# A change to a kernel

A Trainium2 kernel in raw Bass. Each change is traced through the code before it is run; then its result is given, and at the end why.

## The inputs

From the reference program:

~~~python
kernel_name = 'mk_conv_attn_hybrid_d2_conv_nchw384_r2_262ab9'
~~~

The reference program's inputs, by name, type and shape:

~~~text
x: float32 [32, 192, 32, 32]
L0_conv_w_qkv: float32 [576, 192]
L0_conv_b_qkv: float32 [576]
L0_conv_temperature: float32 [8, 1, 1]
L0_conv_w_proj: float32 [192, 192]
L0_conv_b_proj: float32 [192]
L1_attn_Wq: float32 [192, 192]
L1_attn_Wk: float32 [192, 192]
L1_attn_Wv: float32 [192, 192]
L1_ffn_W1: float32 [768, 192]
L1_ffn_b1: float32 [768]
L1_ffn_W2: float32 [192, 768]
L1_ffn_b2: float32 [192]
~~~

## The kernel

This version passes the check below. Parts that the changes do not touch are left out, as marked.

~~~python
from contextlib import ExitStack
import numpy as np
import concourse.bass as bass
from concourse import mybir
F32 = mybir.dt.float32
F16 = mybir.dt.float16
BF16 = mybir.dt.bfloat16
ALU = mybir.AluOpType
ACT = mybir.ActivationFunctionType
AX = mybir.AxisListType
RMAX = bass.bass_isa.ReduceOp.max
RADD = bass.bass_isa.ReduceOp.add
P = 128
# ... lines 14 to 16 left out
TT = NTOK // P
# ... lines 18 to 23 left out
NGROUPS = 5
LN_EPS = 1e-5
Q_EPS = 1e-5
QB = 128.0
NORM_EPS2 = 1e-24
# ... lines 29 to 38 stand in the diff
    return out
BLOCKS = make_blocks()
assert len(BLOCKS) == TICKS
SETS = [(grp, j) for grp in range(3) for j in range(4 if grp == 0 else 8)]
SET_OF = [SETS.index((b[0], b[3])) for b in BLOCKS]
LAST_OF = [max(i for i, b in enumerate(BLOCKS) if b[0] == grp) for grp in range(3)]
def width(i):
    return 512 - max(0, P * BLOCKS[i][3] - 512 * BLOCKS[i][2])
def set_blocks(k):
    return [i for i in range(TICKS) if SET_OF[i] == k]
# ... lines 49 to 52 left out
SUMMED = [sum(sums_of(k) for k in range(i + 1)) for i in range(TICKS)]
def reader(i):
    grp, h, c, j, hh = BLOCKS[i]
    return BLOCKS.index((grp, h, c, 1, hh)) if j == 0 else i
def before_in_acc(i):
    grp, h, c, j, hh = BLOCKS[i]
# ... lines 59 to 67 left out
MAXES = make_max_blocks()
assert len(MAXES) == TICKS
ROWS = [(0, 0), (0, 1), (1, 1), (1, 0)]
ROWS_DONE = [15, 47, 63, 71]
ROWS_AT = [17, 49, 65, 71]
HEADS = [range(4), range(4, 6)]
ROW_STEPS = [2, 5, 8, 10]
SM_PER = TICKS + len(ROWS)
def sm_of_max(x):
    u, i = divmod(x, TICKS)
    return SM_PER * u + i + len([r for r in ROWS_AT if r < i])
def sm_of_rows(u, k):
# ... lines 80 to 98 stand in the diff
FREES = {"wg0": 2, "wg1": 2, "mt": 2}
LN_PER = 26
XSOFT = 9
FRONT_STEPS = len(STEPS)
NEEDS = {"g0": "xt3", "wg0": "g1", "na": "wg1", "mt": "u", "t0": "mt", "qk0": "z3"}
# ... lines 104 to 106 left out
    i = STEPS.index(step)
    return sum(FREES.get(s, 1) for s in STEPS[i % 2:i + 1:2])
# ... lines 109 to 120 stand in the diff
    assert GS == GROUP and B - NGROUPS * GS == 2
    ctx = ExitStack()
    with ctx:
        def sb(name, shape, dt=F32):
            return ctx.enter_context(nc.sbuf_tensor(name, shape, dt))
        def sem(name):
            return ctx.enter_context(nc.semaphore(name))
        ident = sb("ident", [P, P])
        ident16 = sb("ident16", [P, P], F16)
# ... lines 130 to 135 stand in the diff
        RM2 = [sb(f"RM2_{i}", [P, 4, len(HEADS[i])]) for i in range(2)]
        epst = sb("epst", [P, TT])
# ... lines 138 to 152 left out
        XT = sb("XT", [P, TT, C + 1])
        Z = XT[:, :, 0:C]
# ... lines 155 to 165 left out
        QKH = hi_z[:, :].rearrange("p (a b) -> p a b", a=3)
# ... lines 167 to 175 left out
        QKL = odd[:, 12288:15360].rearrange("p (a b) -> p a b", a=3)
        V1 = odd[:, 15360:18432].bitcast(F32).rearrange("p (a b) -> p a b", a=TT)
        QS, KS, V = [QS0, QS1], [KS0, KS1], [V0, V1]
# ... lines 179 to 184 left out
        ACC = [work[:, 512 * i:512 * i + 512] for i in range(RING, RING + 4)]
# ... lines 186 to 191 left out
        stats = sb("stats", [P, TT, 6])
        mv = sb("mv", [P, TT, 2])
        rstd = sb("rstd", [P, TT])
# ... lines 195 to 214 left out
        S = ctx.enter_context(nc.psum_tensor("S", [P, 2, 1024], F32))
        S4 = ctx.enter_context(nc.psum_tensor("S4", [P, 512], F32))
# ... lines 217 to 219 left out
        SM = [S[:, 0, 0:512], S[:, 0, 512:1024]]
        ST = [S[:, 1, 0:512], S[:, 1, 512:1024], S4[:, :]]
# ... lines 222 to 226 left out
        cst_made = sem("cst_made")
# ... lines 228 to 237 left out
        ln_step = sem("ln_step")
        rstd_made = sem("rstd_made")
# ... lines 240 to 246 stand in the diff
        sm_free = [sem(f"sm_free{i}") for i in range(2)]
        row_step = sem("row_step")
        rows_full = sem("rows_full")
        ring_full = sem("ring_full")
# ... lines 251 to 256 stand in the diff
        ln2_step = sem("ln2_step")
        rstd2_made = sem("rstd2_made")
# ... lines 259 to 285 left out
        LAST = NGROUPS
        def after(g, u, per, n):
            return g * (GS * per) + (u * per + n)
        def wait_freed(e, g, u, step, less=0):
            b = bank_of(step)
            e.wait_ge(front_free[b], after(g, u, FRONT_FREES[b], freed(step) - less))
        def fronts_at(tick, run, parts, first, last):
            for k in range(first, last + 1):
                for name, at in parts:
                    if TICKS * (k - 1) + int(at // 1) == tick and (at < 0 or k < GS + 1):
                        run(name, k)
        def t_of(u):
            return T1[:, u, :, :] if 0 < u < GS else T0[:, :, :]
        def high(t):
            return t.bitcast(BF16).rearrange("p a (b two) -> p a b two", two=2)[:, :, :, 1]
        def spans(images):
            return {"max": TICKS * images + (LEAD if images == GROUP else 0), "front": 7 if images == GROUP else 1}
        def wait_bank(e, g, images, i):
            if i < 3:
                return
            _, kind, n = RINGS[images][i - 3]
# ... lines 307 to 312 stand in the diff
        def entries_at(tick, images, kinds):
            return [(i, kind, n) for i, (e, kind, n) in enumerate(RINGS[images]) if e == tick and kind in kinds]
        def entry_of(images, kind, n):
            return [i for i, (_, k, m) in enumerate(RINGS[images]) if (k, m) == (kind, n)][0]
        def rows_at(x):
            return [(x // TICKS, k) for k in range(4) if x >= 0 and ROWS_AT[k] == x % TICKS]
        def alone(e):
            e.sem_inc(passed, 1)
        block = ctx.enter_context(nc.Block())
        @block.sync
        def _(sp):
            for dst, src in ((WT[0:CH + 1, 0, :], wa), (WT[0:CH, 1, :], wb), (WV[:, :, :], wv), (WPT[:, :, :], wpt),
# ... lines 325 to 331 stand in the diff
            def front(g, u, more):
# ... lines 333 to 344 stand in the diff
                sp.dma_start(out[b].rearrange("(c p) n -> p c n", p=CH)[:, :, 512 * hf:512 * hf + 512],
                             OS[:, s, :, :]).then_inc(stored[s], 16)
            for s in range(4):
                sp.sem_inc(stored[s], 16)
# ... lines 349 to 353 left out
            def group_tail(g):
                with sp.Fori(0, GS // 2) as b2:
                    for s in range(4):
                        store(g * GS + b2 * 2 + s // 2, s, g * (2 * GS) + b2 * 4 + (s + 3))
            groups(sp, body, group_tail)
            front(LAST, 1, False)
            for s in range(4):
                store(GS * LAST + s // 2, s, 2 * GS * LAST + s + 3)
            for s in range(4):
                sp.wait_ge(stored[s], 16 * (B // 2 + 1))
        @block.gpsimd
        def _(pool):
            pool.memset(ident[:, :], 0.0).then_inc(cst_made, 1)
            pool.memset(causal[:, :], 0.0).then_inc(cst_made, 1)
            pool.memset(IADD[:, :, :], 0.0).then_inc(cst_made, 1)
            pool.memset(blockmask[:, :, :], 0.0).then_inc(cst_made, 1)
# ... lines 370 to 379 stand in the diff
                               pattern=[[-1, P]], channel_multiplier=1).then_inc(cst_made, 1)
            pool.affine_select(out=IADD[0:CH, :, :], in_=IADD[0:CH, :, :], compare_op=ALU.not_equal, fill=1.0,
                               base=0, pattern=[[CH, 2], [-1, C]], channel_multiplier=1).then_inc(cst_made, 1)
# ... lines 383 to 398 stand in the diff
            pool.wait_ge(prep, 3)
            pool.partition_all_reduce(amax, sc[:, 33:36], P, RMAX).then_inc(prep_all, 1)
# ... lines 401 to 404 left out
            def front_part(name, g, u):
                if name == "nk":
                    pool.wait_ge(norm2_made, after(g, u, 1, 1))
                    pool.tensor_tensor(NK[:, :], NK[:, :], halfneg[0:CH, 0:4], ALU.pow).then_inc(rnorm_made, 1)
                elif name == "rstd":
                    pool.wait_ge(ln_step, after(g, u, 16, 16))
# ... lines 411 to 422 stand in the diff
                    pool.wait_ge(norm_made, after(g, u, 8, 4 * hf + 4))
# ... lines 424 to 430 stand in the diff
            def presum(g, images, x):
                u, i = divmod(x, TICKS)
                grp, h, c, j, hh = BLOCKS[i]
# ... lines 434 to 436 left out
                pool.wait_ge(exp_made, after(g, 0, TICKS, x + 1))
                if j == (1 if c else 0) and 3 * u + grp:
                    pool.wait_ge(ring_full, after(g, 0, RING_PER, entry_of(images, "s", 3 * u + grp - 1) + 1))
                b = before_in_acc(i) if j else None
                acc, new = ACC[hh][:, 512 - w:512], PX[x % RING][:, 0:w]
                if j == 0:
                    alone(pool)
                    o = pool.tensor_copy(ACC[hh][:, 0:P], PX[x % RING][:, 0:P])
                elif j == 1:
                    o = pool.tensor_tensor(acc, PX[(TICKS * u + b) % RING][:, 512 - w:512], new, ALU.add)
# ... lines 447 to 450 left out
            def attention(g, images, first, last):
                end = spans(images)["front"]
                for e in range(first, last):
                    if 1 <= e <= TICKS * images:
                        presum(g, images, e - 1)
# ... lines 456 to 462 stand in the diff
                    pool.wait_ge(ln2_step, ab * LN_PER + 16)
                    pool.tensor_tensor(rstd[:, :], mv[:, :, 1], epst[:, :], ALU.add).then_inc(rstd2_made, 1)
                    pool.wait_ge(rstd2_made, ab * 2 + 1)
                    pool.tensor_tensor(rstd[:, :], rstd[:, :], halfneg[:, 0:TT], ALU.pow).then_inc(rstd2_made, 1)
                    for hf in range(2):
                        pool.wait_ge(ln2_step, ab * LN_PER + (25 + hf))
                        ts = slice(4 * hf, 4 * hf + 4)
                        pool.tensor_tensor(zcat[:, ts, C:2 * C], Z[:, ts, :], zcat[:, ts, 0:C],
                                           ALU.subtract).then_inc(z2lo_made, 1)
                pool.wait_ge(max1_step, (g + 1) * (GS * MH + 1) + MH)
                alone(pool)
                pool.partition_all_reduce(gam1, run1, P, RMAX).then_inc(gam1_made, 1)
                pool.wait_ge(max2_step, (g + 1) * (GS * 2 + 1))
# ... lines 476 to 487 stand in the diff
                FR = FB[bank_of({"g0a": "g0", "g1a": "g1"}.get(name, name))]
                if name not in ("g0", "g1"):
# ... lines 490 to 493 left out
                    elif u:
# ... lines 495 to 558 left out
                else:
                    k = int(name[1:])
                    for t in range(2):
                        for j in range(3):
                            for w in (W3h, W3l):
                                last = mm(FR[:, C * t:C * t + C], zt[:, j, (2 * k + t) * P:(2 * k + t + 1) * P],
# ... lines 565 to 575 left out
            for name in SLOTS:
                front_part(name, 0, 0)
            def score_block(g, x):
# ... lines 579 to 587 stand in the diff
                       stop=not last)
                if last:
                    o = mm(SM[n % 2][:, w - P:w], identb[:, :], causal[:, :], start=False, stop=True)
                o.then_inc(scores_full, 1)
            def turn_rows(g, u, k):
                hg, c = ROWS[k]
                n, m = sm_of_rows(u, k), 3 * len(HEADS[hg])
                pe.wait_ge(row_step, after(g, u, ROW_STEPS[-1], ROW_STEPS[k]))
                pe.wait_ge(sm_free[n % 2], after(g, 0, SM_PER // 2, n // 2))
                for q in range(4):
                    o = mm(SM[n % 2][0:m, P * q:P * q + P], high(RM[hg][:, :, :])[:, 4 * c + q, :], identb[:, :], start=True,
                           stop=True)
                o.then_inc(rows_full, 1)
            def turned_block(g, images, i, x):
                u, b = divmod(x, TICKS)
                grp, h, c, j, hh = BLOCKS[b]
                w, hg = width(b), h // 4
                n = sm_of_rows(u, ROWS.index((hg, c)))
                pe.wait_ge(sm_free[n % 2], after(g, 0, SM_PER // 2, n // 2 + 1))
                wait_bank(pe, g, images, i)
# ... lines 608 to 613 left out
                o.then_inc(ring_full, 1)
            def weigh(g, u, k):
                grp, j = SETS[k]
                blocks = set_blocks(k)
                pe.wait_ge(exp_made, after(g, u, TICKS, blocks[-1] + 1))
# ... lines 619 to 621 left out
                if j == 0 and 3 * u + grp:
                    pe.wait_ge(oT_made, after(g, u, 3, grp))
                for b in blocks:
                    _, h, c, _, hh = BLOCKS[b]
                    w = width(b)
                    o = mm(OUT[32 * hh:32 * hh + 32, 512 - w:512], V[u % 2][:, j, D * h:D * h + D],
                           PX[(TICKS * u + b) % RING][:, 0:w], start=(j == 0), stop=(j == 4 * c + 3),
                           tile_position=(0, 32 * hh))
                o.then_inc(pv_made, 1)
            def attention(g, images, first, last):
                ends = spans(images)
                for e in range(first, last):
                    for i, _, x in entries_at(e, images, "x"):
                        turned_block(g, images, i, x)
                    x = e + LEAD
                    if x < ends["max"]:
                        score_block(g, x)
                    for u in range(images):
# ... lines 640 to 653 stand in the diff
                                o = tr(ST[i % 3][:, P * q:P * q + P], oT[:, P * q:P * q + P], ident[:, :])
                        o.then_inc(ring_full, 1)
                    fronts_at(e, lambda name, u: front_part(name, g, u), SLOTS.items(), 1, ends["front"])
                    if x < ends["max"]:
                        for u, k in rows_at(x):
                            turn_rows(g, u, k)
            attention(0, GS, -LEAD, 0)
            def ffn1(rhs, bank, i):
                for j in range(3):
                    last = mm(bank, W1b[:, j, P * (i % 6):P * (i % 6) + P], rhs[:, j, :],
                              start=(j == 0), stop=(j == 2))
                return last
            def turn_out(src, hf):
                for c in range(2):
                    for t in range(4):
                        o = 512 * c + P * t
# ... lines 670 to 676 stand in the diff
                for step in ("u", "mt"):
                    wait_freed(pe, g, GS + 1, step)
                for st in stacked:
                    pe.wait_ge(st, nb * (GS * STACKS) + STACKS)
                alone(pe)
# ... lines 682 to 733 left out
                with pe.Fori(0, GS // 2) as b2:
                    ab = pe.snap(g * GS + b2 * 2)
                    for s in range(4):
                        pe.wait_ge(o_step, ab * 4 + (4 * (s // 2) + s % 2 + 3))
                        pe.wait_ge(os_made, ab * 2 + (s + 1))
# ... lines 739 to 745 stand in the diff
                    pe.wait_ge(os_made, 2 * GS * LAST + 2 * u + hf + 1)
                    turn_out(lambda t, c: T1[:, u, 4 * hf + t, CH * c:CH * c + CH], hf).then_inc(ot_full, 1)
        @block.scalar
        def _(act):
            A = nc.scalar.activation
# ... lines 751 to 755 left out
            def front_part(name, g, u):
                f = u % 2
                FR = FB[bank_of(name)] if name in STEPS else None
                if name in ("g0a", "g1a", "na", "rb"):
# ... lines 760 to 766 left out
                if name.startswith("ln_round"):
                    hf = int(name[-1])
                    act.wait_ge(norm_made, after(g, u, 8, 4 * hf + 4))
                    A(zcat[:, 4 * hf:4 * hf + 4, 0:C], Z[:, 4 * hf:4 * hf + 4, :], ACT.Copy).then_inc(round_made, 1)
# ... lines 771 to 803 left out
            order = list(SLOTS.items()) + [(n, SMALL_SLOTS[n]) for n in ("xexp", "ln_round0", "ln_round1")]
            order.sort(key=lambda a: a[1])
            for name, _ in order:
                front_part(name, 0, 0)
            def attention(g, images, first, last):
                ends = spans(images)
                for e in range(first, last):
                    for i, _, x in entries_at(e, images, "x"):
                        w = width(x % TICKS)
                        act.wait_ge(ring_full, after(g, 0, RING_PER, i + 1))
                        if x >= RING:
                            u, b = divmod(x - RING, TICKS)
# ... lines 816 to 821 stand in the diff
                            act.wait_ge(pv_made, after(g, u, len(SETS), SET_OF[LAST_OF[grp]] + 1))
                            if n:
# ... lines 824 to 842 stand in the diff
                        act.wait_ge(z2t_full, ab * 4 + (k + 1))
                        alone(act)
                        zv = ZP[k % 2].bitcast(F16).rearrange("p (j n) -> p j n", j=4)
                        A(Z2[:, b, k // 2, :, 256 * (k % 2):256 * (k % 2) + 256], zv[:, 0:3, :],
                          ACT.Copy).then_inc(z2t_made, 1)
                def abs_y1(ab):
                    for m in range(MH):
                        act.wait_ge(y1_full, ab * MH + (m + 1))
                        act.wait_ge(max1_step, ab * MH + g + (m + 1))
                        A(JUNK[:, m, :], S[:, m % 2, :], ACT.Abs, bias=B1[:, m:m + 1]).then_inc(abs_made, 1)
# ... lines 853 to 859 left out
                with act.Fori(0, GS) as b:
                    ab = act.snap(g * GS + b)
                    for i in range(12):
# ... lines 863 to 865 left out
                        A(H[:, i % MH, :], Y[i % 4], ACT.Gelu, bias=rb1[:, i % MH:i % MH + 1],
                          scale=r1).then_inc(gelu_made, 1)
                        if i % MH == 4:
                            hf = i // MH
                            act.wait_ge(gelu_made, ab * 12 + (MH * hf + 8))
                            alone(act)
                            act.wait_ge(y2_full, ab * 4 + (2 * hf + 2))
                            A(HS[:, hf, 0, 2:4, :], H[:, 2:4, :], ACT.Copy).then_inc(hhi_copied, 1)
# ... lines 874 to 877 left out
                        put_out(s, a2 * 4 + (s + 5))
# ... lines 879 to 885 stand in the diff
        @block.vector
        def _(dve):
# ... lines 888 to 917 left out
            link(v.tensor_scalar(vback, amax[:, 2:3], 1.0 / WTOP, None, ALU.mult))
            for i, w in enumerate(kinds):
                link(v.tensor_scalar(w, w, wscale[:, i:i + 1], None, ALU.mult))
            link(v.tensor_copy(W3h[:, :, :], W3f[:, :, :]))
            link(v.tensor_tensor(W3l[:, :, :], W3f[:, :, :], W3h[:, :, :], ALU.subtract))
            dve.wait_ge(prep_all, 2)
            link(v.tensor_scalar(sum1, sum1, 1.0 / (2 * g1 * C), None, ALU.mult))
            link(v.tensor_scalar(sum2, sum2, 1.0 / (g2 * HID), None, ALU.mult))
            link(v.memset(W1b[:, :, :], 0.0))
            link(v.memset(W2b[:, :, :], 0.0))
            for wf, wc, wbin, gs, means in ((W1f, W1c, W1b, g1, sum1), (W2f, W2c, W2b, g2, sum2)):
                for g in range(NGROUPS):
                    cols = slice(gs * g, gs * g + gs)
                    link(v.tensor_scalar(wc[:, :, cols], wf[:, :, cols], means[:, g:g + 1], None, ALU.is_lt))
# ... lines 932 to 938 stand in the diff
                if part == "stats":
                    for t in tiles:
                        v.bn_stats(stats[:, t, :], src(t)).then_inc(step, 1)
                    for i, t in enumerate(tiles):
                        dve.wait_ge(step, step_base + (2 * tiles[0] + i + 1))
                        alone(dve)
                        v.bn_aggr(mv[:, t, :], stats[:, t, :]).then_inc(step, 1)
                elif part == "norm":
                    dve.wait_ge(rs_sem, rs_value)
                    for t in tiles:
                        v.tensor_scalar(Z[:, t, :], src(t), mv[:, t, 0:1], rstd[:, t:t + 1], ALU.subtract,
                                        ALU.mult).then_inc(step, 1)
                else:
                    dve.wait_ge(step, step_base + 16 + tiles[-1] + 1)
                    ts = slice(tiles[0], tiles[-1] + 1)
                    v.tensor_copy(zcat[:, ts, 0:C], Z[:, ts, :]).then_inc(step, 1)
            def front_part(name, g, u):
# ... lines 956 to 958 left out
                if name in ("wg0", "wg1"):
                    c, m = int(name[2]), CH + 1 - int(name[2])
                    if name == "wg0" and u:
                        for st in stacked:
                            dve.wait_ge(st, after(g, u, STACKS, 0))
                    dve.wait_ge(front_full, after(g, u, FRONT_STEPS, STEPS.index(name) + 1))
                    v.tensor_tensor(PROD[0:m, c, :], FR[0:m, 0:2 * C], WT[0:m, c, :], ALU.mult).then_inc(free, 1)
                elif name == "norms":
                    dve.wait_ge(front_full, after(g, u, FRONT_STEPS, STEPS.index("na") + 1))
                    v.tensor_scalar(NK[:, :], FR[0:CH, C:C + 4], NORM_EPS2, None, ALU.max).then_inc(norm2_made, 1)
                    v.tensor_copy(LOG, FR[0:CH, 256:256 + C].rearrange("p (a b) -> p a b", a=2)).then_inc(free, 1)
                elif name == "rdiag":
                    dve.wait_ge(rnorm_made, after(g, u, 1, 1))
                    v.tensor_tensor(RD[:, :, :], ident[0:CH, 0:CH].unsqueeze(1).broadcast_to([CH, 2, CH]),
                                    NK[:, 2:4].unsqueeze(2).broadcast_to([CH, 2, CH]), ALU.mult).then_inc(xsoft, 1)
                    v.tensor_tensor(rqt, NK[:, 0:2], tempc[:, :], ALU.mult).then_inc(xsoft, 1)
                elif name == "logits":
                    dve.wait_ge(front_full, after(g, u, FRONT_STEPS, STEPS.index("rb") + 1))
                    dve.wait_ge(xsoft, after(g, u, XSOFT, 2))
                    for j in range(2):
                        v.scalar_tensor_tensor(out=LOG[:, j, :], in0=LOG[:, j, :], scalar=rqt[:, j:j + 1],
                                               in1=FR[0:CH, CH * j:CH * j + CH],
                                               op0=ALU.mult, op1=ALU.mult).then_inc(xsoft, 1)
# ... lines 982 to 986 left out
                elif name == "attn":
# ... lines 988 to 990 left out
                    for j in range(2):
                        v.tensor_scalar(ATT[:, j, :], ATT[:, j, :], xrec[:, j:j + 1], None,
                                        ALU.mult).then_inc(xsoft, 1)
                elif name == "mt":
                    dve.wait_ge(front_full, after(g, u, FRONT_STEPS, STEPS.index("mt") + 1))
                    for c in range(2):
                        m = CH + 1 - c
# ... lines 998 to 1008 stand in the diff
                    cols = slice(512 * (i % 2), 512 * (i % 2) + 512)
                    v.scalar_tensor_tensor(out=QKL[:, i // 2, cols], in0=FR, scalar=qkback,
                                           in1=QKH[:, i // 2, cols], op0=ALU.mult,
# ... lines 1012 to 1019 stand in the diff
            later = sorted([(name, at + name.startswith("qk")) for name, at in order], key=lambda a: a[1])
            def max_block(g, x):
                u, i = divmod(x, TICKS)
                h, qt, k0, w, _ = MAXES[i]
                n, hg = sm_of_max(x), h // 4
                dve.wait_ge(scores_full, after(g, 0, TICKS, x + 1))
                if k0:
                    o = RM2[hg][:, qt - 4, h - 4 * hg:h - 4 * hg + 1]
                else:
                    o = RM[hg][:, qt, h - 4 * hg:h - 4 * hg + 1]
                v.tensor_reduce(o, SM[n % 2][:, 0:w], AX.X, ALU.max, negate=True).then_inc(sm_free[n % 2], 1)
            def split_rows(g, u, k):
                hg, c = ROWS[k]
                nh, n = len(HEADS[hg]), sm_of_max(TICKS * u + ROWS_DONE[k])
                r = RM[hg][:, 4 * c:4 * c + 4, :]
                parts = [r[:, :, nh * t:nh * t + nh] for t in range(3)]
                done = after(g, u, ROW_STEPS[-1], ROW_STEPS[k - 1] if k else 0)
                dve.wait_ge(sm_free[n % 2], after(g, 0, SM_PER // 2, n // 2 + 1))
                if c:
                    v.tensor_tensor(parts[0], parts[0], RM2[hg][:, :, :], ALU.min).then_inc(row_step, 1)
                    dve.wait_ge(row_step, done + 1)
                cut = high(RM[hg][:, :, :])[:, 4 * c:4 * c + 4, :]
# ... lines 1042 to 1047 stand in the diff
                return t[:, :, P:C].rearrange("p (c i) e -> p i c e", c=2)
            def add_to_t1(g, images, i, n):
                u, grp = divmod(n, 3)
                dve.wait_ge(ring_full, after(g, 0, RING_PER, i + 1))
                dve.wait_ge(rec_made, after(g, 0, 3, n + 1))
                v.tensor_tensor(fin.rearrange("p (h d) -> p h d", h=16), ST[i % 3].rearrange("p (h d) -> p h d", h=16),
                                rsums[:, :].unsqueeze(2).broadcast_to([P, 16, D]), ALU.mult).then_inc(t1_step, 1)
                dve.wait_ge(t1_step, after(g, 0, 6, 2 * n + 1))
                f = fin.rearrange("p (i e) -> p i e", i=4) if grp < 2 else fin.rearrange("p (i c e) -> p i c e", i=4, c=2)
                v.tensor_tensor(tiles_of(T1[:, u, :, :], grp), f, tiles_of(t_of(u), grp), ALU.add).then_inc(t1_step, 1)
            def attention(g, images, first, last):
# ... lines 1059 to 1078 stand in the diff
                    dve.wait_ge(st, nb * (GS * STACKS) + STACKS)
                def norm2(b, ab, part, tiles):
                    layer_norm(lambda t: T1[:, b, t, :], ln2_step, ab * LN_PER, rstd2_made, ab * 2 + 2, part, tiles)
# ... lines 1082 to 1086 left out
                for part, tiles in (("stats", range(TT)), ("norm", range(TT)), ("round", halves[0]), ("round", halves[1])):
                    norm2(0, g * GS, part, tiles)
                with dve.Fori(0, GS - 1) as b:
                    ab = dve.snap(g * GS + b)
                    b1, ab1 = dve.snap(b + 1), dve.snap(ab + 1)
                    norm2(b1, ab1, "stats", range(TT))
# ... lines 1093 to 1108 left out
                v.tensor_scalar(r1, gr, QB, None, ALU.mult).then_inc(quant1_step, 1)
                dve.wait_ge(quant1_step, q0 + 3)
                v.tensor_scalar(rb1, B1[:, :], r1, None, ALU.mult).then_inc(quant1_step, 1)
                def split_h(ab, hf):
                    for p in range(3):
# ... lines 1114 to 1125 left out
                        v.scalar_tensor_tensor(out=lo, in0=H[:, ms, :], scalar=QB - Q_EPS, in1=hi, op0=ALU.min,
                                               op1=ALU.subtract).then_inc(hlo_made, 1)
# ... lines 1128 to 1161 left out
                v.tensor_scalar(c2, ge2, (QB - Q_EPS) / QB, None, ALU.mult).then_inc(quant2_step, 1)
                v.tensor_scalar(c2n, ge2, -(QB - Q_EPS) / QB, None, ALU.mult).then_inc(quant2_step, 1)
                dve.wait_ge(quant2_step, q0 + 4)
                v.tensor_scalar(r2, gr2, QB, None, ALU.mult).then_inc(quant2_step, 1)
                dve.wait_ge(quant2_step, q0 + 5)
                alone(dve)
                with dve.Fori(0, GS // 2) as b2:
                    for u in range(2):
# ... lines 1170 to 1175 left out
                        for hf in range(2):
                            dve.wait_ge(o_step, ab * 4 + (hf + 1))
# ... lines 1178 to 1184 stand in the diff
    from concourse.bass_utils import run_bass_kernel_spmd as run
    (x, wqkv, bqkv, temp, wp, bp, wq, wk, wv, w1, b1, w2, b2) = [np.asarray(a) for a in (
# ... lines 1187 to 1190 left out
    stack = lambda a: np.concatenate([a, a], 0).reshape(3, P, -1).transpose(1, 0, 2)
# ... lines 1192 to 1214 left out
~~~

## The check

Each version is built for the chip and then run in the instruction-level simulator with its race detector on. The run must end, and the outputs must be finite and agree with the reference within bounds. A version can fail by a data race, a semaphore race, a deadlock, NaN or inf, wrong values, a read of memory that it has not written, or a refusal by the build. The simulator fills memory that was never written with NaN and refuses most reads of bytes that still belong to an earlier tile.

## Change 1, to the kernel above

~~~diff
--- before.py
+++ after.py
@@ -29,10 +29,10 @@
 MASKED = -1e30
 WTOP = 16.0
 TICKS = 72
-LEAD = 40
+LEAD = 37
 RING = 12
 SMALL_CHUNK, LARGE_CHUNK = range(4), range(4, 8)
-STACKS = 8 * 16
+STACKS = 16 * 16
 def make_blocks():
     out = [(c, h, c, j, h) for c in range(2) for j in range(4 * c + 4) for h in range(4)]
     out += [(2, h, c, j, h - 4 + 2 * c) for j in range(8) for c in ((1, 0) if j < 4 else (1,)) for h in (4, 5)]
@@ -80,19 +80,21 @@
     return SM_PER * u + ROWS_AT[k] + 1 + k
 def ring_of(images):
     out = []
-    for e in range(TICKS * images + 8):
+    for e in range(TICKS * images + 10):
         if e < TICKS * images:
             out.append((e, "x", e))
         for u in range(images):
             for grp in range(3):
                 if e == TICKS * u + LAST_OF[grp] + 5:
                     out.append((e, "s", 3 * u + grp))
-                if e == TICKS * u + LAST_OF[grp] + 7:
+                if e == TICKS * u + LAST_OF[grp] + 6:
+                    out.append((e, "e", 3 * u + grp))
+                if e == TICKS * u + LAST_OF[grp] + 8:
                     out.append((e, "b", 3 * u + grp))
     return out
 GROUP = 6
 RINGS = {images: ring_of(images) for images in (2, GROUP)}
-RING_PER = 78
+RING_PER = 81
 assert len(RINGS[GROUP]) == RING_PER * GROUP and len(RINGS[2]) == RING_PER * 2
 STEPS = ["xt0", "xt1", "xt2", "xt3", "g0", "g1", "wg0", "wg1", "na", "rb", "u", "mt", "t0", "t1", "t2", "t3",
          "z0", "z1", "z2", "z3", "qk0", "qk1", "qk2", "qk3", "qk4", "qk5", "v0", "v1", "v2", "v3"]
@@ -109,12 +111,12 @@
 FRONT_FREES = [freed(STEPS[-2]), freed(STEPS[-1])]
 assert FRONT_STEPS % 2 == 0
 SLOTS = {"xt0": -38, "xt1": -36, "xt2": -34, "xt3": -32, "g0a": -30, "g0": -29, "g1a": -27, "g1": -26, "wg0": -24,
-         "wg1": -22, "na": -20, "rb": -15, "u": -9, "mt": -6, "t0": 0, "t1": 1, "t2": 2, "t3": 3, "z0": 12, "z1": 13,
-         "z2": 14, "z3": 15, "qk0": 16, "qk1": 17, "qk2": 18, "qk3": 19, "qk4": 20, "qk5": 21, "v0": 24, "v1": 26,
-         "v2": 28, "v3": 30}
-SMALL_SLOTS = {"norms": -19, "nk": -18.5, "rdiag": -17, "logits": -14, "xexp": -13, "attn": -11, "ln_stats0": 2,
-               "ln_stats1": 4, "rstd": 4.5, "ln_norm0": 5, "ln_norm1": 6, "ln_round0": 7, "ln_round1": 8, "lo0": 8.5,
-               "lo1": 9}
+         "wg1": -22, "na": -20, "rb": -15, "u": -9, "mt": -6, "t0": 0, "t1": 1, "t2": 2, "t3": 3, "z0": 14, "z1": 15,
+         "z2": 16, "z3": 17, "qk0": 18, "qk1": 19, "qk2": 20, "qk3": 21, "qk4": 22, "qk5": 23, "v0": 25, "v1": 27,
+         "v2": 29, "v3": 31}
+SMALL_SLOTS = {"norms": -19, "nk": -18.5, "rdiag": -17, "logits": -14, "xexp": -13, "attn": -11, "ln_stats0": 1,
+               "ln_stats1": 2, "ln_stats2": 3, "ln_stats3": 4, "rstd": 4.5, "ln_norm0": 6, "ln_norm1": 7, "ln_norm2": 8,
+               "ln_norm3": 9, "ln_round0": 8, "ln_round1": 10, "lo0": 9.5, "lo1": 11}
 def hybrid_kernel(nc, x, wa, wb, wv, wpt, bp, temp, w3, w1, b1, w2, b2, out):
     B = x.shape[0]
     GS = B // NGROUPS
@@ -130,6 +132,8 @@
         identb = sb("identb", [P, P], BF16)
         causal = sb("causal", [P, P], BF16)
         ones = sb("ones", [P, CH])
+        EH = sb("EH", [P, 4])
+        sT = sb("sT", [P, 512])
         SEL = [sb(f"SEL{i}", [P, len(HEADS[i]), P], BF16) for i in range(2)]
         MR = [sb(f"MR{i}", [P, NTOK], BF16) for i in range(2)]
         RM = [sb(f"RM{i}", [P, TT, 3 * len(HEADS[i])]) for i in range(2)]
@@ -240,7 +244,7 @@
         zlo_made = sem("zlo_made")
         qkhi_made = sem("qkhi_made")
         qklo_made = sem("qklo_made")
-        stacked = [sem(f"stacked{i}") for i in range(2)]
+        stacked = [sem(f"stacked{i}") for i in range(3)]
         norm_made = sem("norm_made")
         round_made = sem("round_made")
         scores_full = sem("scores_full")
@@ -251,6 +255,7 @@
         exp_made = sem("exp_made")
         summed = sem("summed")
         rec_made = sem("rec_made")
+        sT_made = sem("sT_made")
         pv_made = sem("pv_made")
         oT_made = sem("oT_made")
         t1_step = sem("t1_step")
@@ -307,6 +312,8 @@
             if kind == "x":
                 e.wait_ge(exp_made, after(g, 0, TICKS, n + 1))
             elif kind == "s":
+                e.wait_ge(sT_made, after(g, 0, 3, n + 1))
+            elif kind == "e":
                 e.wait_ge(rec_made, after(g, 0, 3, n + 1))
             else:
                 e.wait_ge(t1_step, after(g, 0, 6, 2 * n + 1))
@@ -325,7 +332,7 @@
                              (tempc[:, :], temp), (W3f[:, :, :], w3), (W1f[:, :, :], w1), (B1[:, :], b1),
                              (W2f[:, :, :], w2), (B2[:, :], b2)):
                 sp.dma_start(dst, src).then_inc(w_in, 16)
-            sp.wait_ge(cst_made, 15)
+            sp.wait_ge(cst_made, 16)
             sp.dma_start(IADD[CH:CH + 1, 0, :], bp).then_inc(bias_in, 16)
             def load_x(b):
                 sp.dma_start(X[0:CH, :, :], x[b].rearrange("(c p) n -> p c n", p=CH)).then_inc(x_in, 16)
@@ -333,12 +340,13 @@
                 if more:
                     sp.wait_ge(front_full, after(g, u, FRONT_STEPS, STEPS.index("t3") + 1))
                     load_x(g * GS + (u + 1))
-                sp.wait_ge(qklo_made, after(g, u, 6, 6))
-                for grp in range(2):
-                    for r, stack, srcs in ((grp, QS, (QKH, QKL, QKH, QKL)), (2 + grp, KS, (QKH, QKH, QKL, QKL))):
-                        for part in range(4):
-                            sp.dma_start(stack[u % 2][32 * part:32 * part + 32, 3 * grp:3 * grp + 3, :],
-                                         srcs[part][32 * r:32 * r + 32, :, :]).then_inc(stacked[grp], 16)
+                for m in range(3):
+                    sp.wait_ge(qklo_made, after(g, u, 6, 2 * m + 2))
+                    for grp in range(2):
+                        for r, stack, srcs in ((grp, QS, (QKH, QKL, QKH, QKL)), (2 + grp, KS, (QKH, QKH, QKL, QKL))):
+                            for part in range(4):
+                                sp.dma_start(stack[u % 2][32 * part:32 * part + 32, 3 * grp + m, :],
+                                             srcs[part][32 * r:32 * r + 32, m, :]).then_inc(stacked[m], 16)
             def store(b, s, n):
                 hf = s % 2
                 sp.wait_ge(os_made, n)
@@ -370,10 +378,11 @@
             pool.memset(ones[:, :], 1.0).then_inc(cst_made, 1)
             pool.memset(halfneg[:, :], -0.5).then_inc(cst_made, 1)
             pool.memset(epst[:, :], LN_EPS).then_inc(cst_made, 1)
+            pool.memset(EH[:, :], 0.0).then_inc(cst_made, 1)
             for i in range(2):
                 pool.memset(SEL[i][:, :, :], 0.0).then_inc(cst_made, 1)
                 pool.memset(MR[i][:, :], 0.0).then_inc(cst_made, 1)
-            pool.wait_ge(cst_made, 11)
+            pool.wait_ge(cst_made, 12)
             pool.affine_select(out=ident[:, :], in_=ident[:, :], compare_op=ALU.not_equal, fill=1.0, base=0,
                                pattern=[[-1, P]], channel_multiplier=1).then_inc(cst_made, 1)
             pool.affine_select(out=causal[:, :], in_=causal[:, :], compare_op=ALU.is_ge, fill=MASKED, base=0,
@@ -383,16 +392,18 @@
             bm = blockmask[:, :, :].rearrange("p m (h d) -> p m h d", d=XD)
             pool.affine_select(out=bm, in_=bm, compare_op=ALU.is_ge, fill=MASKED, base=0,
                                pattern=[[0, 2], [-XD, CH // XD], [0, XD]], channel_multiplier=1).then_inc(cst_made, 1)
-            pool.wait_ge(cst_made, 15)
+            pool.wait_ge(cst_made, 16)
             pool.affine_select(out=bm, in_=bm, compare_op=ALU.is_ge, fill=MASKED, base=XD - 1,
                                pattern=[[0, 2], [XD, CH // XD], [0, XD]], channel_multiplier=-1).then_inc(cst_made, 1)
+            pool.affine_select(out=EH[:, :], in_=EH[:, :], compare_op=ALU.not_equal, fill=1.0, base=0,
+                               pattern=[[-32, 4]], channel_multiplier=1).then_inc(cst_made, 1)
             pool.tensor_copy(ident16[:, :], ident[:, :]).then_inc(cst_made, 1)
             pool.tensor_copy(identb[:, :], ident[:, :]).then_inc(cst_made, 1)
             for t in range(3):
                 for i in range(2):
                     nh = len(HEADS[i])
                     if t:
-                        pool.wait_ge(cst_made, 18 + 2 * (t - 1) + i + 1)
+                        pool.wait_ge(cst_made, 20 + 2 * (t - 1) + i + 1)
                     pool.affine_select(out=SEL[i][:, :, :], in_=SEL[i][:, :, :], compare_op=ALU.not_equal, fill=1.0,
                                        base=-t * nh, pattern=[[-1, nh], [0, P]],
                                        channel_multiplier=1).then_inc(cst_made, 1)
@@ -411,12 +422,6 @@
                     pool.tensor_tensor(rstd[:, :], mv[:, :, 1], epst[:, :], ALU.add).then_inc(rstd_made, 1)
                     pool.wait_ge(rstd_made, after(g, u, 2, 1))
                     pool.tensor_tensor(rstd[:, :], rstd[:, :], halfneg[:, 0:TT], ALU.pow).then_inc(rstd_made, 1)
-                elif name.startswith("ln_norm"):
-                    pool.wait_ge(rstd_made, after(g, u, 2, 2))
-                    alone(pool)
-                    for t in range(4 * int(name[-1]), 4 * int(name[-1]) + 4):
-                        pool.tensor_scalar(Z[:, t, :], t_of(u)[:, t, :], mv[:, t, 0:1], rstd[:, t:t + 1], ALU.subtract,
-                                           ALU.mult).then_inc(norm_made, 1)
                 elif name.startswith("lo"):
                     hf = int(name[-1])
                     ts = slice(4 * hf, 4 * hf + 4)
@@ -424,7 +429,7 @@
                     pool.wait_ge(round_made, after(g, u, 2, hf + 1))
                     pool.tensor_tensor(zcat[:, ts, C:2 * C], Z[:, ts, :], zcat[:, ts, 0:C],
                                        ALU.subtract).then_inc(zlo_made, 1)
-            order = sorted([a for a in SMALL_SLOTS.items() if a[0] in ("nk", "rstd", "ln_norm0", "ln_norm1", "lo0", "lo1")],
+            order = sorted([a for a in SMALL_SLOTS.items() if a[0] in ("nk", "rstd", "lo0", "lo1")],
                            key=lambda a: a[1])
             for name, _ in order:
                 front_part(name, 0, 0)
@@ -456,7 +461,7 @@
                     fronts_at(e, lambda name, u: front_part(name, g, u), order, 1, end)
             attention(0, GS, -LEAD, 0)
             def body(g):
-                attention(g, GS, 0, TICKS * GS + 8)
+                attention(g, GS, 0, TICKS * GS + 10)
             def group_tail(g):
                 with pool.Fori(0, GS) as b:
                     ab = pool.snap(g * GS + b)
@@ -476,12 +481,12 @@
                 alone(pool)
                 pool.partition_all_reduce(gam2, run2, P, RMAX).then_inc(gam2_made, 1)
             groups(pool, body, group_tail)
-            attention(LAST, 2, 0, 2 * TICKS + 8)
+            attention(LAST, 2, 0, 2 * TICKS + 10)
         @block.tensor
         def _(pe):
             mm = nc.tensor.matmul
             tr = nc.tensor.transpose
-            pe.wait_ge(cst_made, 24)
+            pe.wait_ge(cst_made, 26)
             pe.wait_ge(w_in, 16 * 10)
             pe.wait_ge(w_ready, 1)
             def front_part(name, g, u):
@@ -579,9 +584,8 @@
                 u, i = divmod(x, TICKS)
                 h, qt, k0, w, last = MAXES[i]
                 n = sm_of_max(x)
-                if i == 0:
-                    for st in stacked:
-                        pe.wait_ge(st, after(g, u, STACKS, STACKS))
+                if i % TICKS in (0, 4, 8):
+                    pe.wait_ge(stacked[i // 4], after(g, u, STACKS, STACKS))
                 if n >= 2:
                     pe.wait_ge(sm_free[n % 2], after(g, 0, SM_PER // 2, n // 2))
                 o = mm(SM[n % 2][:, 0:w], QS[u % 2][:, h, P * qt:P * qt + P], KS[u % 2][:, h, k0:k0 + w], start=True,
@@ -640,14 +644,17 @@
                         for k in range(len(SETS)):
                             if TICKS * u + pv_tick(k) == e:
                                 weigh(g, u, k)
-                    for i, kind, n in entries_at(e, images, "sb"):
+                    for i, kind, n in entries_at(e, images, "seb"):
                         wait_bank(pe, g, images, i)
                         if kind == "s":
                             pe.wait_ge(summed, after(g, n // 3, SUMMED[-1], SUMMED[LAST_OF[n % 3]]))
+                            for hh in range(4):
+                                o = mm(ST[i % 3][32 * hh:32 * hh + 32, :], ones[:, 0:32], ACC[hh][:, :], start=True, stop=True,
+                                       tile_position=(0, 32 * hh))
+                        elif kind == "e":
+                            pe.wait_ge(sT_made, after(g, 0, 3, n + 1))
                             for q in range(4):
-                                for hh in range(4):
-                                    o = mm(ST[i % 3][:, 4 * q + hh:4 * q + hh + 1], ACC[hh][:, P * q:P * q + P], ones[:, 0:1],
-                                           start=True, stop=True)
+                                o = mm(ST[i % 3][:, 4 * q:4 * q + 4], sT[:, P * q:P * q + P], EH[:, :], start=True, stop=True)
                         else:
                             pe.wait_ge(oT_made, after(g, 0, 3, n + 1))
                             for q in range(4):
@@ -670,7 +677,7 @@
                         last = tr(S[0:CH, hf, o:o + P], src(t, c), ident[:, :])
                 return last
             def body(g):
-                attention(g, GS, 0, TICKS * GS + 8)
+                attention(g, GS, 0, TICKS * GS + 10)
             def group_tail(g):
                 nb = g + 1
                 pe.wait_ge(t1_step, nb * (GS * 6))
@@ -739,7 +746,7 @@
                         turn_out(lambda t, c: OT[:, s, C * t + CH * c:C * t + CH * c + CH], s % 2).then_inc(ot_full, 1)
                 pe.wait_ge(os_made, nb * (2 * GS) + 2)
             groups(pe, body, group_tail)
-            attention(LAST, 2, 0, 2 * TICKS + 8)
+            attention(LAST, 2, 0, 2 * TICKS + 10)
             pe.wait_ge(t1_step, B * 6)
             for u in range(2):
                 for hf in range(2):
@@ -816,6 +823,11 @@
                             act.wait_ge(pv_made, after(g, u, len(SETS), SET_OF[b] + 1))
                             act.wait_ge(summed, after(g, u, SUMMED[-1], SUMMED[reader(b)]))
                         A(PX[x % RING][:, 0:w], ST[i % 3][:, 0:w], ACT.Exp).then_inc(exp_made, 1)
+                    for i, _, n in entries_at(e, images, "s"):
+                        act.wait_ge(ring_full, after(g, 0, RING_PER, i + 1))
+                        if n:
+                            act.wait_ge(ring_full, after(g, 0, RING_PER, entry_of(images, "e", n - 1) + 1))
+                        A(sT[:, :], ST[i % 3][:, :], ACT.Copy).then_inc(sT_made, 1)
                     for n in range(3 * images):
                         u, grp = divmod(n, 3)
                         if e == TICKS * u + LAST_OF[grp] + 4:
@@ -824,19 +836,12 @@
                                 act.wait_ge(ring_full, after(g, 0, RING_PER, entry_of(images, "b", n - 1) + 1))
                             A(oT, OUT[:, :], ACT.Copy).then_inc(oT_made, 1)
                     fronts_at(e, lambda name, u: front_part(name, g, u), order, 1, ends["front"])
-                    x = e + LEAD
-                    if x < ends["max"]:
-                        for u, k in rows_at(x):
-                            hg, c = ROWS[k]
-                            n, m = sm_of_rows(u, k), 3 * len(HEADS[hg])
-                            act.wait_ge(rows_full, after(g, u, 4, k + 1))
-                            A(MR[hg][0:m, 512 * c:512 * c + 512], SM[n % 2][0:m, :], ACT.Copy).then_inc(sm_free[n % 2], 1)
             attention(0, GS, -LEAD, 0)
             def put_out(s, full):
                 act.wait_ge(ot_full, full)
                 A(OS[:, s, :, :], S[0:CH, s % 2, :].rearrange("p (c n) -> p c n", c=2), ACT.Copy).then_inc(os_made, 1)
             def body(g):
-                attention(g, GS, 0, TICKS * GS + 8)
+                attention(g, GS, 0, TICKS * GS + 10)
             def group_tail(g):
                 def put_z2(b, ab):
                     for k in range(4):
@@ -879,7 +884,7 @@
                 for s in range(4):
                     act.wait_ge(stored[s], (g + 1) * (GS // 2 * 16) + 16)
             groups(act, body, group_tail)
-            attention(LAST, 2, 0, 2 * TICKS + 8)
+            attention(LAST, 2, 0, 2 * TICKS + 10)
             for s in range(4):
                 act.wait_ge(stored[s], 16 * (GS // 2 * LAST + 1))
                 put_out(s, 2 * GS * LAST + s + 5)
@@ -932,7 +937,7 @@
                     link(v.scalar_tensor_tensor(out=wbin[:, :, cols], in0=wf[:, :, cols], scalar=means[:, g:g + 1],
                                                 in1=wc[:, :, cols], op0=ALU.is_gt, op1=ALU.subtract))
             dve.wait_ge(prep_all, 3)
-            dve.wait_ge(cst_made, 24)
+            dve.wait_ge(cst_made, 26)
             dve.wait_ge(bias_in, 16)
             v.memset(X[CH:CH + 1, 0, :], 1.0).then_inc(w_ready, 1)
             def layer_norm(src, step, step_base, rs_sem, rs_value, part, tiles=range(TT)):
@@ -998,11 +1003,16 @@
                         v.tensor_tensor(MT[0:m, c, :], FR[0:m, C * c:C * c + C], IADD[0:m, c, :],
                                         ALU.add).then_inc(free, 1)
                 elif name.startswith("ln"):
-                    tiles = range(4, 8) if name.endswith("1") else range(4)
+                    k = int(name[-1])
+                    tiles = range(2 * k, 2 * k + 2)
                     if name.startswith("ln_stats"):
-                        for t in tiles[0] // 2, tiles[2] // 2:
-                            wait_freed(dve, g, u, f"t{t}")
-                    layer_norm(lambda t: t_of(u)[:, t, :], ln_step, after(g, u, 16, 0), None, None, "stats", tiles)
+                        wait_freed(dve, g, u, f"t{k}")
+                        layer_norm(lambda t: t_of(u)[:, t, :], ln_step, after(g, u, 16, 0), None, None, "stats", tiles)
+                    else:
+                        dve.wait_ge(rstd_made, after(g, u, 2, 2))
+                        for t in tiles:
+                            v.tensor_scalar(Z[:, t, :], t_of(u)[:, t, :], mv[:, t, 0:1], rstd[:, t:t + 1], ALU.subtract,
+                                            ALU.mult).then_inc(norm_made, 1)
                 elif name.startswith("qk"):
                     i = int(name[2:])
                     dve.wait_ge(qkhi_made, after(g, u, 6, i + 1))
@@ -1012,8 +1022,8 @@
                                            op1=ALU.subtract).then_inc(qklo_made, 1)
                     dve.wait_ge(qklo_made, after(g, u, 6, i + 1))
                     dve.sem_inc(free, 1)
-            order = list(SLOTS.items()) + [(n, SMALL_SLOTS[n]) for n in ("norms", "rdiag", "logits", "attn", "ln_stats0",
-                                                                          "ln_stats1")]
+            order = list(SLOTS.items()) + [(n, SMALL_SLOTS[n]) for n in SMALL_SLOTS
+                                             if n in ("norms", "rdiag", "logits", "attn") or n[:7] in ("ln_stat", "ln_norm")]
             order.sort(key=lambda a: a[1])
             for name, _ in order:
                 front_part(name, 0, 0)
@@ -1042,6 +1052,11 @@
                 v.tensor_tensor(parts[1], parts[0], cut[:, :, 0:nh], ALU.subtract).then_inc(row_step, 1)
                 dve.wait_ge(row_step, done + c + 1)
                 v.tensor_tensor(parts[2], parts[1], cut[:, :, nh:2 * nh], ALU.subtract).then_inc(row_step, 1)
+            def turned_rows(g, u, k):
+                hg, c = ROWS[k]
+                n, m = sm_of_rows(u, k), 3 * len(HEADS[hg])
+                dve.wait_ge(rows_full, after(g, u, 4, k + 1))
+                v.tensor_copy(MR[hg][0:m, 512 * c:512 * c + 512], SM[n % 2][0:m, :]).then_inc(sm_free[n % 2], 1)
             def tiles_of(t, grp):
                 if grp < 2:
                     return t[:, 4 * grp:4 * grp + 4, 0:P]
@@ -1059,20 +1074,23 @@
                 ends = spans(images)
                 for e in range(first, last):
                     x = e + LEAD
+                    if x <= ends["max"]:
+                        for u, k in rows_at(x - 1):
+                            turned_rows(g, u, k)
                     if x < ends["max"]:
                         max_block(g, x)
                         if x % TICKS in ROWS_DONE:
                             split_rows(g, x // TICKS, ROWS_DONE.index(x % TICKS))
-                    for i, kind, n in entries_at(e, images, "sb"):
-                        if kind == "s":
+                    for i, kind, n in entries_at(e, images, "seb"):
+                        if kind == "e":
                             dve.wait_ge(ring_full, after(g, 0, RING_PER, i + 1))
                             v.reciprocal(rsums[:, :], ST[i % 3][:, 0:16]).then_inc(rec_made, 1)
-                        else:
+                        elif kind == "b":
                             add_to_t1(g, images, i, n)
                     fronts_at(e, lambda name, u: front_part(name, g, u), later, 1, ends["front"])
             attention(0, GS, -LEAD, 0)
             def body(g):
-                attention(g, GS, 0, TICKS * GS + 8)
+                attention(g, GS, 0, TICKS * GS + 10)
             def group_tail(g):
                 nb = g + 1
                 for st in stacked:
@@ -1178,7 +1196,7 @@
                             v.scalar_tensor_tensor(out=OT[:, 2 * u + hf, :], in0=OT[:, 2 * u + hf, :], scalar=r2,
                                                    in1=T1H[:, b, hf, :], op0=ALU.mult, op1=ALU.add).then_inc(o_step, 1)
             groups(dve, body, group_tail)
-            attention(LAST, 2, 0, 2 * TICKS + 8)
+            attention(LAST, 2, 0, 2 * TICKS + 10)
 def kernel(x, L0_conv_w_qkv, L0_conv_b_qkv, L0_conv_temperature, L0_conv_w_proj, L0_conv_b_proj, L1_attn_Wq,
            L1_attn_Wk, L1_attn_Wv, L1_ffn_W1, L1_ffn_b1, L1_ffn_W2, L1_ffn_b2):
     import concourse.bacc as bacc
~~~

### Trace

1. The hunks in order.
- Constants: `LEAD` 40 to 37; `STACKS` 128 to 256.
- `ring_of`: a new kind "e" at `LAST_OF+6`, "b" moved to +8, range end +10, `RING_PER` 81.
- `SLOTS`: z, qk and v steps move later, xt0 stays at -38. `SMALL_SLOTS`: four stats and four norm parts.
- New SBUF `EH` [128,4] and `sT` [128,512]; three `stacked` semaphores; `sT_made`; new arms in `wait_bank`.
- SP: `cst_made` 16; stack DMAs split by m.
- Pool: `EH` memset and select, counts 12, 16, 20; the norm leaves Pool; ends become +10.
- PE: `cst_made` 26; `stacked[i // 4]` at i 0, 4, 8; sums as four row-tiled matmuls, then "e" matmuls with `EH`.
- ACT: copies ST to `sT`; the MR copy leaves ACT.
- DVE: stats and norm by pairs, `turned_rows`, reciprocal on "e".

2. Constants. Memsets before the first wait become 12. Four selects (ident, causal, IADD, bm) give 16. The second bm select, EH, ident16 and identb give 20. Six SEL selects give 26. The SEL wait at t=1, i=0 is 20+0+0+1 = 21, the first SEL select of t=0. PE and DVE wait for 26, so EH is complete before its first read. This closes.

3. Ring count. Per image there are 72 "x", 3 "s", 3 "e" and 3 "b", which is 81. The last "b" of six images sits at 360+71+8 = 439, below 432+10. Both asserts hold.

4. Stacks. For each m: 2 groups × 2 stacks × 4 parts = 16 DMAs of 16, so 256 per image per semaphore. SP waits `qklo_made` at 2m+2; `qk` i writes QKL index i//2, so m is complete after i=2m+1. Stack index 3*grp+m makes head h depend on semaphore h%3. PE waits at i=0, 4, 8, which fits heads 0, 1, 2 four blocks each, with head 3 on m=0. The order in `make_max_blocks` is left out, so that part stays unsettled. Waits before reuse (`wg0`, the group tails) loop over all of `stacked`.

5. Sums path. "s" writes 32 equal rows per hh into ST[i%3] with M=32 at column tile 32*hh. The operands are `ones[:, 0:32]` and ACC, both in SBUF, N=512, one bank. ACT waits `ring_full` i+1 and, for n>0, the "e" entry of n-1 before overwriting `sT`. PE "e" waits `sT_made` n+1. `EH` has ones at partition 32*c in column c, so column c receives the sum for hh=c, the layout 4q+hh of before. `wait_bank` releases "s" on `sT_made` and "e" on `rec_made`. ST rows are all written before ACT reads 128 partitions. This closes.

6. Rows on DVE. `turned_rows` runs at x for rows of x-1. For k=3, ROWS_DONE and ROWS_AT are both 71; DVE splits at x=71, PE turns at the end of x=71, and DVE copies at x=72 before `max_block`. For two images the guard `x <= ends["max"]` reaches 144 and serves row 143. The group boundary has x-1=468, offset 36, in no ROWS_AT. `sm_free` keeps being incremented once per entry, and a DVE read of PSUM with a bf16 SBUF output is legal.

7. Layer norm. Stats k waits for t{k} freed and covers tiles 2k, 2k+1. The count reaches 16 after stats3, and `rstd` at slot 4.5 follows slots 1 to 4. Norms give 8 increments; `ln_round0` waits for 4, from norm0 and norm1. The order on DVE (6, 7, 8, 9) is sorted by slot.

8. Prologue range. Does LEAD 37 still cover every front slot? Pool, PE, ACT and DVE run image 0 by `front_part(name, 0, 0)`, then `attention(0, GS, -LEAD, 0)`, so e runs -37, -36, ..., -1. `fronts_at` fires when `TICKS * (k - 1) + int(at // 1) == tick`, with k from 1. For image 1, xt0 needs tick 0 + (-38) = -38. The loop begins at -37. With LEAD 40 it began at -40 and -38 was met. The next call is the body of group 0 from tick 0, where k=2 xt0 fires at 34; no tick equals -38. Hence xt0 of image 1 in group 0 is never issued, by PE or by its consumer. Later groups are unaffected: k=7 fires at 432-38 = 394.

9. What the skipped step leaves. `front_full` counts 30 per image (`FRONT_STEPS`), so after image 0 it is 30. Image 1's xt1, xt2 and so on give 31, 32, one short of the numbering. A reader of step s waits `after(g, u, FRONT_STEPS, STEPS.index(s) + 1)`. DVE `norms` for image 1 waits for 30+9 = 39; after PE's "na" the count is 38. Only the next step, rb, can bring 39, and its RD operand comes from DVE `rdiag`, behind `norms` in DVE program order and behind `rnorm_made`, which Pool raises only after `norm2_made`. PE's own wait before rb is in left-out lines.

10. Could the one-short counts slip through by borrowing the next step? `wait_freed` uses absolute counts per bank: `front_free[0]` also lacks xt0's increment for image 1. DVE `ln_stats2` waits for `freed("t2")` on bank 0. With xt0 missing, the count needs one free from beyond t2, which is z0 in that bank. z0 feeds on zcat, made from Z, whose norm waits `rstd_made`, which Pool raises after `ln_step` reaches 16, which needs `ln_stats2`. That is a closed cycle even if the earlier steps borrowed their way through. DVE never leaves that wait; `max_block` behind it stops freeing SM, so PE stops as well.

11. Could something else fail earlier? The skip removes a write and its paired read, and the counts are too low, so the waits on these counts become stricter, not looser. The first blocked wait falls in the prologue, at xt1 or xt2 of image 1 if they use the same counting. The added SBUF is 2064 bytes per partition; the total cannot be formed from the printed lines.

12. Weighing. The skipped xt0 of image 1 is certain on every schedule and leaves `front_full` and `front_free[0]` one short for ever. The head order of `MAXES` is only an unseen detail and would matter later. The forecast is that the engines stop waiting on one another during the first group's prologue or soon after.

Verdict before the run: it deadlocks (chance of passing: 4 in 100).

### Result

The version deadlocked.

~~~text
DeadlockException: Deadlock detected!
simulate(): machine quiescent with 29 timeline(s) still parked — deadlock:
  core 0 I-14150: parked on SemWait { wait: SyncWait { sync_type: semaphore, id: 107, ant_name: Some("front_full"), wait_mode: sem_ge_imm, wait_value: Some(32), wait_reg: None }, receive_overhead_ns: 8 }
  core 0 I-19822: parked on SemWait { wait: SyncWait { sync_type: semaphore, id: 124, ant_name: Some("scores_full"), wait_mode: sem_ge_imm, wait_value: Some(5), wait_reg: None }, receive_overhead_ns: 7 }
[cut]
~~~

## Trying a fix

Step 8 found it: `xt0` at -38 lies before the first tick, -37. The message's `front_full` 32 is the reader of image 1's `xt1` (30 + 2). `scores_full` 5 is DVE's `max_block` for x = 4 at tick -33, likely behind PE's bank wait in `xt2`. The rest is cut.

~~~diff
--- before.py
+++ after.py
@@ -111,5 +111,5 @@
 FRONT_FREES = [freed(STEPS[-2]), freed(STEPS[-1])]
 assert FRONT_STEPS % 2 == 0
-SLOTS = {"xt0": -38, "xt1": -36, "xt2": -34, "xt3": -32, "g0a": -30, "g0": -29, "g1a": -27, "g1": -26, "wg0": -24,
+SLOTS = {"xt0": -37, "xt1": -36, "xt2": -34, "xt3": -32, "g0a": -30, "g0": -29, "g1a": -27, "g1": -26, "wg0": -24,
          "wg1": -22, "na": -20, "rb": -15, "u": -9, "mt": -6, "t0": 0, "t1": 1, "t2": 2, "t3": 3, "z0": 14, "z1": 15,
          "z2": 16, "z3": 17, "qk0": 18, "qk1": 19, "qk2": 20, "qk3": 21, "qk4": 22, "qk5": 23, "v0": 25, "v1": 27,
~~~

With `xt0` at -37, the prologue issues it for image 1 on every engine, still before `xt1` at -36, so both counts regain their missing increments. Later images take it at tick 35 of the preceding image, well after `v3` at 31. `LEAD` stays 37. The remaining risks were hidden by this stop: the unprinted order of `MAXES` behind `stacked[i // 4]`, and the new sums path. The printed counts of the latter close, so passing is likely. Chance of passing: 86 in 100.

The patched version passed the check.

The run confirms that the missing `xt0` was the fault; the patched version was not run on a chip. The patch cures it and keeps `LEAD` at 37; `xt0` and `xt1` now stand one tick apart instead of two. A `LEAD` of 38 would also reach the old slot. "on every engine" is too wide: Pool's `order` has no `xt0`. "tick 35 of the preceding image" is false: image 2's `xt0` falls in image 0's attention.

## Why change 1 failed

The rule comes from the code: `fronts_at` runs a step only when `TICKS * (k - 1) + int(at // 1) == tick`, so a slot below the first tick of `attention(0, GS, -LEAD, 0)` is dropped in silence for image 1, while `after` and `freed` go on counting it. The old `LEAD` of 40 protected these lines, as it began two ticks before the earliest slot. The semaphore counts are unreachable on a chip too, so it would hang (not run).

The trace in hindsight. The forecast was right, and step 8 decided it. Step 10 is false where it says "DVE never leaves that wait" of `ln_stats2`: DVE is parked earlier, in `max_block`, and never reaches image 1's `ln_stats2`. Its last clause is false too: PE is not stopped by a lack of freed SM, because DVE is itself waiting for a score that PE never issued. The missing free likely bites at xt2 already, as step 11 allowed with "xt1 or xt2". The borrowing in steps 9 and 10 rested on left-out waits and was not needed. Step 1 is false where it calls the four sums matmuls row-tiled: the output's start partition `32 * hh` moves the column tile, as step 5 says; the verdict does not rest on it. The head order in step 4 stays unseen in `MAXES`, but the patched version leaves those `stacked` waits as they were and passes, so it is likely no fault in the simulator.

To carry over. When a constant that also sets the start of a prologue loop is lowered, compare the new first tick with the earliest slot matched by equality in that loop, since a step below it is silently skipped and the absolute semaphore counts fall short.
